# A change to a kernel

A Trainium2 kernel in raw Bass. Each change is traced through the code before it is run; then its result is given, and at the end why.

## The inputs

The reference program's inputs, by name, type and shape:

~~~text
x: float32 [1250, 512]
src: int32 [40000]
dst: int32 [40000]
L0_gnn_w_self: float32 [512, 512]
L0_gnn_w_neigh: float32 [512, 512]
L0_gnn_bias: float32 [512]
L0_gnn_gamma: float32 [512]
L0_gnn_beta: float32 [512]
L0_mix_w_qkv: float32 [512, 1536]
L0_mix_proj_mat: float32 [8, 64, 64]
L0_mix_w_proj: float32 [512, 512]
L0_mix_b_proj: float32 [512]
L0_ffn_ln_scale: float32 [512]
L0_ffn_ln_bias: float32 [512]
L0_ffn_shared_in_w: float32 [2048, 512]
L0_ffn_shared_out_w: float32 [512, 1024]
L0_ffn_shared_out_b: float32 [512]
L0_ffn_expert_in_w: float32 [2048, 512]
L0_ffn_expert_out_weight: float32 [8, 512, 1024]
L0_ffn_expert_out_bias: float32 [8, 512]
L0_ffn_group_gate_w: float32 [2, 512]
L0_ffn_expert_gate_w: float32 [8, 512]
L0_ffn_group_bias: float32 [2]
L0_ffn_expert_bias: float32 [8]
~~~

## The kernel

This version passes the check below. Parts that the changes do not touch are left out, as marked.

~~~python
from contextlib import ExitStack
import numpy as np
import concourse.bass as bass
from concourse import mybir
F32 = mybir.dt.float32
F16 = mybir.dt.float16
I32 = mybir.dt.int32
ALU = mybir.AluOpType
ACT = mybir.ActivationFunctionType
AX = mybir.AxisListType
NODES = 1250
EDGES = 40000
DIM = 512
HEADS = 8
HD = DIM // HEADS
HID = 1024
EXP = 8
EPG = 4
P = 125
TILES = NODES // P
C = DIM // 128
J = HID // 128
PAIRS = HEADS // 2
ETILES = EDGES // P
BLK = 125
NBLK = NODES // BLK
SUB = 25
SUBS = BLK // SUB
NSUB = NODES // SUB
CH = 8
KEYS = SUB * TILES
ROUNDS = ETILES // CH
EXTRA = NBLK * (ROUNDS - 1)
ITEMS = EXTRA + 1
FIX = NBLK - 1
G0 = 4
NFIX = FIX * SUBS
EW = ETILES + CH * (ROUNDS + 1)
RING = 4
KRING = 4
ROUND = 1.5 * 2.0 ** 23
EPS = 1e-5
WS = 256.0
HS = 16.0
NSLOT = 8
NSTG = 2
GROUPS = [(0, 4), (4, 4), (8, 2)]
MEANS = [(0, 1, 2), (3, 4, 5), (6, 7), (8, 9)] + [()] * 8
PARTS = [(0, 112), (112, P)]
U_V, U_PROJ, U_SELF, U_NEIGH = 0, 1, 2, 3
U_EIN, U_SIN, U_EXP = 4, 8, 12
U_SOUT = U_EXP + 2 * EXP
UNITS = U_SOUT + 2
TOPK = 2
ST = 128
NT = (TOPK * NODES - EXP) // ST + EXP
NG = NT + 1
ROWW = 2 * HID
def unit_needs(u):
    if u < NSLOT - 2:
        return None
    old = u - NSLOT
    for last, what in ((-1, ("q_mm", 3 * PAIRS)), (U_V, ("kv_mm", TILES)), (U_PROJ, ("pr_mm", TILES)), (U_NEIGH, ("gn_mm", TILES)), (U_EIN + 3, ("eh_mm", 2 * TILES)),
                       (U_SIN + 3, ("h_mm", 3 * J))):
        if old <= last:
            return what
    return "expert", (old - U_EXP) // 2
def build(nc, a, out):
    with ExitStack() as ctx:
        def sb(name, shape, dt=F32):
            return ctx.enter_context(nc.sbuf_tensor(name, shape, dt))
        def sem(name):
            return ctx.enter_context(nc.semaphore(name))
        PS = ctx.enter_context(nc.psum_tensor("banks", [128, 8, 512], F32))
        ps = [PS[:, i, :] for i in range(8)]
# ... lines 76 to 78 left out
        xT = sb("xT", [128, 2, C, NODES], F16)
        nacc, nagg = 2 * NBLK * DIM, 2 * C * NODES
        big = sb("big", [128, nacc + nagg], F16)
        W = sb("W", [128, NSLOT, 2, 2048], F16)
        stg = sb("stg", [128, NSTG, 2048])
        aggacc = big[:, 0:nacc].bitcast(F32).rearrange("p (b d) -> p b d", b=NBLK)
        qphi = big[:, 0:2 * PAIRS * NODES].bitcast(F32).rearrange("p (r n) -> p r n", r=PAIRS)
        scr = big[:, nacc:nacc + nagg].bitcast(F32)
        aggT = big[:, nacc:nacc + nagg].rearrange("p (s c n) -> p s c n", s=2, c=C)
        hT = big[:, 0:2 * J * NODES].rearrange("p (s j n) -> p s j n", s=2, j=J)
        wqk = stg[:, :, :].rearrange("p u n -> p (u n)").rearrange("p (k n) -> p k n", k=8)
        Wqp = W[:, NSLOT - 2:NSLOT, :, :].rearrange("p k s (c n) -> p s k c n", c=C)
        mscr = xnf[:, :, :].rearrange("p t d -> p (t d)")
# ... lines 92 to 100 left out
        def scr_v(t):
            return stv[:, t % 2, :].rearrange("p (r n) -> p r n", r=PAIRS)
        def attn(t):
            return mscr[0:P, 512 * (t % 2):512 * (t % 2) + 512].rearrange("p (z n) -> p z n", z=2)
        def attT(t):
            return mscr[:, 1024 + 1000 * (t % 2):2024 + 1000 * (t % 2)].bitcast(F16)[:, 0:2 * C * P].rearrange(
                "p (s c n) -> p s c n", s=2, c=C)
# ... lines 108 to 112 left out
        kvbd = sb("kvbd", [128, PAIRS, 130])
# ... lines 114 to 127 left out
        L = sb("L", [P, TILES, 10])
# ... lines 129 to 158 left out
        CT = [half16[:, z * NODES:(z + 1) * NODES].rearrange("p (t d) -> p t d", t=TILES) for z in range(2)]
# ... lines 160 to 172 left out
        h_rows = nc.dram_tensor("h_rows", (NODES, ROWW), F16).ap()
        y_rows = nc.dram_tensor("y_rows", ((NT + 2) * ST, DIM), F32).ap()
        tok_of = nc.dram_tensor("tok_of", (NG * ST, 1), I32).ap()
# ... lines 176 to 183 left out
                 "k_mm", "kv_mm", "ring_free", "k_neg", "q_neg", "k_exp", "k_rel", "v_ev", "k_rdy", "kvacc_mm", "kvbd_rdy",
                 "q_mm", "q_exp", "q_rel", "q_rdy",
                 "at_mm", "at_z", "at_rdy", "tT_mm", "tT_h", "tT_rdy", "pr_mm", "pr_add",
                 "gn_mm", "gn_cp",
                 "y_rdy", "yT_mm", "yT_a", "yT_h", "yT_rdy", "gws_rdy", "v_ones", "gate_mm", "gt_req", "gt_exp", "cnt_rdy", "cntT_mm", "cntT_ev",
                 "eh_mm", "eh_silu", "eh_f", "eh_h", "eh_l", "rt_sel", "rt_mm", "tok_zero", "etab_rdy", "slots_rdy", "tok_put", "tok_ld",
                 "g_rdy", "turned", "hg_h", "hg_l", "me_mm", "y_cp", "y_st",
                 "h_mm", "h_silu", "h_f", "h_h", "h_rdy", "so_mm", "so_add", "yg_use", "stored")
        S = {n: sem(n) for n in names}
        hr_st = [sem(f"hr_st{i}") for i in range(2)]
        g_in = [sem(f"g_in{i}") for i in range(2)]
        yg_in = [sem(f"yg_in{i}") for i in range(4)]
        stg_in = [sem(f"stg_in{i}") for i in range(NSTG)]
        block = ctx.enter_context(nc.Block())
        kvb = [ps[3], ps[5]]
        qb = [ps[0], ps[1], ps[2], ps[4]]
        turned = [PS[:, 2 * z:2 * z + 2, :].rearrange("p b (j n) -> p (b j) n", n=ST) for z in range(2)]
        sobank = [ps[i] for i in (5, 6, 7, 0, 1, 2, 3, 4)]
        def late_units(e):
            return range(U_EXP + 2 * e + 6, min(U_EXP + 2 * e + 8, UNITS))
        @block.sync
        def _(sp):
            sp.dma_start(scr[0:80, 3940:4440].bitcast(I32), a["dst"].rearrange("(p n) -> p n", p=80)).then_inc(S["ld_edges"], 16)
            for p0, p1 in PARTS:
                sp.dma_start(keyT[p0:p1, 0:ETILES].bitcast(I32), a["dstT"][p0:p1, :]).then_inc(S["ld_edges"], 16)
                sp.dma_start(scr[p0:p1, 3300:3300 + ETILES].bitcast(I32), a["srcT"][p0:p1, :]).then_inc(S["ld_edges"], 16)
            xv = a["x"].rearrange("(t p) d -> p t d", p=P)
            for g, (t0, nt) in enumerate(GROUPS):
                for p0, p1 in PARTS:
                    sp.dma_start(x[p0:p1, t0:t0 + nt, :], xv[p0:p1, t0:t0 + nt, :]).then_inc(S[f"ld_x{g}"], 16)
            sp.dma_start(wqk, a["wqkT"]).then_inc(S["ld_wqk"], 16)
            sp.wait_ge(S["pool_bd"], 1)
            for h in range(HEADS):
                r, o = h // 2, HD * (h % 2)
                sp.dma_start(projbd[o:o + HD, r, o:o + HD], a["proj_mat"][h]).then_inc(S["ld_bd"], 16)
            for z in range(2):
                sp.dma_start(ob[9 * z:9 * z + 9, :], a["ob"]).then_inc(S["ld_small"], 16)
# ... lines 221 to 241 left out
        def _(pool):
            n_ch = [0]
            def link(ins):
                n_ch[0] += 1
                ins.then_inc(S["pool_ch"], 1)
                pool.wait_ge(S["pool_ch"], n_ch[0])
# ... lines 248 to 252 left out
            g.iota(scr[0:16, 1088:1089].bitcast(I32), pattern=[[1, 1]], base=0, channel_multiplier=1).then_inc(S["iota_rdy"], 1)
            g.iota(scr[0:NBLK, 1300:1300 + EXTRA].bitcast(I32), pattern=[[1, EXTRA]], base=0, channel_multiplier=0).then_inc(S["iota_rdy"], 1)
            link(g.memset(ident[:, :], 0.0))
            link(g.memset(tri[:, :], 0.0))
# ... lines 257 to 262 left out
            g.memset(projbd[:, :, :], 0.0).then_inc(S["pool_bd"], 1)
            g.memset(kvbd[:, :, :], 0.0).then_inc(S["pool_const"], 1)
            g.memset(ones16[:, :], 1.0).then_inc(S["pool_const"], 1)
            g.iota(kbase[:, :].bitcast(I32), pattern=[[KEYS, NSUB]], base=0, channel_multiplier=0).then_inc(S["iota_rdy"], 1)
# ... lines 267 to 270 left out
            def rows_low(t):
                pool.wait_ge(S["xs_h"], t + 1)
                g.tensor_tensor(xs[:, 1, t, :], xn[:, t, :], xs[:, 0, t, :], ALU.subtract).then_inc(S["xs_l"], 1)
            def wp_low(n):
                k = (n + 4) % 8
                pool.wait_ge(S["wp_h"], n + 1)
                sl = slice((k % 4) * 128, (k % 4) * 128 + 128)
                g.tensor_tensor(Wqp[:, 1, k // 4, :, sl], wps[n].rearrange("p (c n) -> p c n", c=C), Wqp[:, 0, k // 4, :, sl],
                                ALU.subtract).then_inc(S["wp_rdy"], 1)
# ... lines 280 to 312 left out
            def gather(i):
                g.indirect_dma_start(hg[i % 2], None, h_rows, bass.IndirectOffsetOnAxis(ap=tokidx[:, i:i + 1], axis=0)
                                     ).then_inc(g_in[i % 2], 16)
            def gathered(i):
                pool.wait_ge(g_in[i % 2], 16 * (i // 2 + 1))
                pool.nop().then_inc(S["g_rdy"], 1)
# ... lines 319 to 355 left out
        def _(act):
            s = nc.scalar
            def unit(u):
                act.wait_ge(stg_in[u % NSTG], 16 * (u // NSTG + 1))
                what = unit_needs(u)
                if what and what[0] == "expert":
                    act.wait_ge(S["me_mm"], ends[what[1]] + 1)
                elif what:
                    act.wait_ge(S[what[0]], what[1])
                s.activation(W[:, u % NSLOT, 0, :], stg[:, u % NSTG, :], ACT.Copy, scale=WS).then_inc(S["w_h"], 1)
            sq = [0]
            def sqrts(t0, nt):
                sq[0] += 1
                act.wait_ge(S["sq_req"], sq[0])
                s.activation(rs[:, 1, t0:t0 + nt], rs[:, 0, t0:t0 + nt], ACT.Sqrt).then_inc(S["sq_done"], 1)
            act.wait_ge(S["pool_const"], 1)
            s.activation(ident16[:, :], ident[:, :], ACT.Copy).then_inc(S["id_rdy"], 1)
            def rows_high(t):
                act.wait_ge(S["xn_rdy"], t + 1)
                s.activation(xs[:, 0, t, :], xn[:, t, :], ACT.Copy).then_inc(S["xs_h"], 1)
            def xT_out(t):
                act.wait_ge(S["xT_mm"], t + 1)
                s.activation(xT[:, :, :, t * P:(t + 1) * P],
                             PS[:, 2 * (t % 2):2 * (t % 2) + 2, 0:C * P].rearrange("p s (c n) -> p s c n", c=C), ACT.Copy).then_inc(S["xT_rdy"], 1)
            def wp_out(n):
                act.wait_ge(S["wp_mm"], n + 1)
                s.activation(wps[n], ps[6 + n % 2][:, :], ACT.Copy, scale=WS).then_inc(S["wp_a"], 1)
            def wp_high(n):
                k = (n + 4) % 8
                act.wait_ge(S["wp_a"], n + 1)
                s.activation(Wqp[:, 0, k // 4, :, (k % 4) * 128:(k % 4) * 128 + 128],
                             wps[n].rearrange("p (c n) -> p c n", c=C), ACT.Copy).then_inc(S["wp_h"], 1)
            sqrts(*GROUPS[0])
            for t in range(4):
# ... lines 390 to 416 left out
            def counts_out(i, q):
                n = min(2, SUBS - 2 * q)
                s.activation(CT[i % 2][:, :, 2 * SUB * q:2 * SUB * q + SUB * n],
                             ps[q][:, 0:n * KEYS].rearrange("p (d t) -> p t d", t=TILES), ACT.Copy).then_inc(S["ct_rdy"], 1)
            def aggregate_out(i):
                act.wait_ge(S["agg_mm"], i + 1)
                if i == 0:
                    act.wait_ge(S["wp_rdy"], 8)
                s.activation(aggacc[0:BLK, i, :], ps[4][0:BLK, :], ACT.Copy).then_inc(S["agg_ev"], 1)
            def key_phi(t):
                o = 1024 * (t % 2)
                if t == 0:
                    act.wait_ge(S["xs_l"], TILES)
                act.wait_ge(S["k_mm"], t + 1)
                if t >= 2:
                    act.wait_ge(S["k_rdy"], t - 1)
                s.activation(mscr[0:P, o:o + 512], ps[6][0:P, :], ACT.Relu, scale=-1 / WS).then_inc(S["k_neg"], 1)
                s.activation(mscr[0:P, o + 512:o + 1024], ps[6][0:P, :], ACT.Relu, scale=1 / WS).then_inc(S["k_rel"], 1)
                act.wait_ge(S["k_neg"], t + 1)
                s.activation(mscr[0:P, o:o + 512], mscr[0:P, o:o + 512], ACT.Exp, scale=-1.0).then_inc(S["k_exp"], 1)
            def value_out(t):
                act.wait_ge(S["kv_mm"], t + 1)
                if t >= 2:
                    act.wait_ge(S["kvacc_mm"], t - 1)
                s.activation(scr_v(t)[:, :, 0:128], ps[7][0:P, :].rearrange("p (r n) -> p r n", r=PAIRS), ACT.Copy,
                             scale=1 / WS).then_inc(S["v_ev"], 1)
            for g in range(NFIX):
                i, j = g // SUBS, g % SUBS
                if j in (1, 3, 4):
                    act.wait_ge(S["oh_used"], g + 1)
                    if j == 1 and i >= 2:
                        act.wait_ge(S["agg_mm"], i - 1)
                        act.wait_ge(S["deg_a"], i - 1)
                    counts_out(i, j // 2)
                if j == 4 and i:
                    aggregate_out(i - 1)
                if g >= G0 and (g - G0) % 4 == 0 and g < G0 + 4 * TILES:
                    key_phi((g - G0) // 4)
                if g >= G0 and (g - G0) % 4 == 2 and g < G0 + 4 * TILES:
                    value_out((g - G0) // 4)
            aggregate_out(FIX - 1)
            act.wait_ge(S["tab_rdy"], 1)
            items = act.value_load(tab[0:1, 2 * ITEMS:2 * ITEMS + 1], min_val=1, max_val=ITEMS)
            with act.Fori(0, items) as i:
                for q in range(3):
                    n = min(2, SUBS - 2 * q)
                    act.wait_ge(S["x_used"], i * SUBS + min(2 * q + 2, SUBS))
                    s.activation(CT[0][:, :, 2 * SUB * q:2 * SUB * q + SUB * n],
                                 ps[q][:, 0:n * KEYS].rearrange("p (d t) -> p t d", t=TILES), ACT.Copy).then_inc(S["x_ct"], 1)
            def means_T(b):
                act.wait_ge(S["aT_mm"], b + 1)
                s.activation(aggT[:, 0, :, b * BLK:(b + 1) * BLK], ps[6 + b % 2][:, 0:C * BLK].rearrange("p (c n) -> p c n", c=C),
                             ACT.Copy).then_inc(S["aT_h"], 1)
            n = 0
            for t0, nt in GROUPS:
                for r in range(PAIRS):
                    o, w = 1024 * (n % 2), nt * P
                    act.wait_ge(S["q_mm"], n + 1)
                    if n >= 2:
                        act.wait_ge(S["q_rdy"], n - 1)
                    else:
                        act.wait_ge(S["k_rdy"], TILES)
                    s.activation(mscr[:, o:o + w], qb[n % 4][:, 0:w], ACT.Relu, scale=-1 / WS).then_inc(S["q_neg"], 1)
                    s.activation(mscr[:, o + 512:o + 512 + w], qb[n % 4][:, 0:w], ACT.Relu, scale=1 / WS).then_inc(S["q_rel"], 1)
                    act.wait_ge(S["q_neg"], n + 1)
                    s.activation(mscr[:, o:o + w], mscr[:, o:o + w], ACT.Exp, scale=-1.0).then_inc(S["q_exp"], 1)
                    for b in (range(3), range(3, NBLK))[n] if n < 2 else ():
                        means_T(b)
                    if n in (4, 8):
                        unit(n // 4)
                    n += 1
            for t in range(TILES):
                act.wait_ge(S["tT_mm"], t + 1)
                if t >= 2:
                    act.wait_ge(S["pr_mm"], t - 1)
                s.activation(attT(t)[:, 0], ps[6 + t % 2][:, 0:C * P].rearrange("p (c n) -> p c n", c=C), ACT.Copy).then_inc(S["tT_h"], 1)
                if 1 <= t <= 6:
                    unit(2 + t)
            def gnn_out(t):
                act.wait_ge(S["gn_mm"], t + 1)
                s.copy(xn[:, t, :], ps[t % 4][0:P, :]).then_inc(S["gn_cp"], 1)
            def yT_high(n):
                (t0, nt), c = GROUPS[n // C], n % C
                o, w = 512 * (n % 2), nt * P
                act.wait_ge(S["yT_mm"], n + 1)
                if n >= 2:
                    act.wait_ge(S["yT_rdy"], n - 1)
                s.activation(ysc[:, o:o + w], ps[6 + n % 2][:, 0:w], ACT.Identity, scale=lnsb[:, 0, c:c + 1],
                             bias=lnsb[:, 1, c:c + 1]).then_inc(S["yT_a"], 1)
                act.wait_ge(S["yT_a"], n + 1)
                s.activation(xT[:, 0, c, t0 * P:t0 * P + w], ysc[:, o:o + w], ACT.Copy).then_inc(S["yT_h"], 1)
            def hid_e(t, us=(0, 1)):
                for u in us:
                    n = 2 * t + u
                    act.wait_ge(S["eh_mm"], n + 1)
                    if n >= 2:
                        act.wait_ge(S["eh_f"], n - 1)
                    s.activation(mscr[0:P, 512 * u:512 * (u + 1)], ps[2 * u][0:P, :], ACT.Silu, scale=1 / WS).then_inc(S["eh_silu"], 1)
                    act.wait_ge(S["eh_f"], n + 1)
                    if t >= 2 and u == 0:
                        act.wait_ge(hr_st[t % 2], 16 * (t // 2))
                    s.activation(hrow[t % 2][:, 512 * u:512 * (u + 1)], mscr[0:P, 1024 + 512 * u:1536 + 512 * u],
                                 ACT.Copy).then_inc(S["eh_h"], 1)
            act.wait_ge(S["tok_zero"], 2)
            act.dma_start(tok_of.rearrange("(p i) o -> p (i o)", p=128), zero_i[:, :]).then_inc(S["y_st"], 16)
# ... lines 522 to 560 left out
            act.wait_ge(S["gt_req"], 1)
            s.activation(gt[:, 1], gt[:, 0], ACT.Exp).then_inc(S["gt_exp"], 1)
            for t in range(5, TILES):
                hid_e(t)
# ... lines 565 to 587 left out
            def high(i):
                act.wait_ge(S["turned"], i + 1)
                s.activation(hgT[:, bass.ds(i % 2, 1), 0].rearrange("p z j n -> p (z j) n"), turned[0], ACT.Copy).then_inc(S["hg_h"], 1)
            def result(i):
                act.wait_ge(S["me_mm"], i + 1)
                act.wait_ge(S["y_st"], 16 * i + 16)
                s.activation(yb, ps[4][:, :], ACT.Copy).then_inc(S["y_cp"], 1)
                act.wait_ge(S["y_cp"], i + 1)
                act.dma_start(y_rows[bass.ds(i * ST, ST), :], yb).then_inc(S["y_st"], 16)
# ... lines 597 to 610 left out
        def _(dve):
# ... lines 612 to 614 left out
            def link(ins):
                n_ch[0] += 1
                ins.then_inc(S["dve_ch"], 1)
                dve.wait_ge(S["dve_ch"], n_ch[0])
            def unit(u):
                dve.wait_ge(S["w_h"], u + 1)
                v.scalar_tensor_tensor(out=W[:, u % NSLOT, 1, :], in0=stg[:, u % NSTG, :], scalar=WS,
                                       in1=W[:, u % NSLOT, 0, :], op0=ALU.mult, op1=ALU.subtract).then_inc(S["w_rdy"], 1)
            sq = [0]
            def rsqrt(k, var, eps, t0, nt):
                r = [rs[:, j, t0:t0 + nt] for j in range(8)]
                link(v.tensor_scalar(r[0], var, eps, None, ALU.add))
                sq[0] += 1
                v.tensor_scalar(r[2], r[0], -0.5, None, ALU.mult).then_inc(S["sq_req"], 1)
                dve.wait_ge(S["sq_done"], sq[0])
                link(v.reciprocal(r[3], r[1]))
                link(v.tensor_tensor(r[4], r[3], r[3], ALU.mult))
                link(v.tensor_tensor(r[4], r[4], r[2], ALU.mult))
                link(v.scalar_tensor_tensor(out=r[k], in0=r[4], scalar=1.5, in1=r[3], op0=ALU.add, op1=ALU.mult))
            def stats(src, t0, nt, ready=None):
                for t in range(t0, t0 + nt):
                    if ready is not None:
                        dve.wait_ge(S[ready], t + 1)
                    ins = v.bn_stats(st[:, t, :], src[:, t, :])
                link(ins)
                for t in range(t0, t0 + nt):
                    ins = v.bn_aggr(mv[:, t, :], st[:, t, :])
                link(ins)
            def norm(g):
                t0, nt = GROUPS[g]
                dve.wait_ge(S[f"ld_x{g}"], 16 * len(PARTS))
                stats(x, t0, nt)
                rsqrt(5, mv[:, t0:t0 + nt, 1], EPS, t0, nt)
                for t in range(t0, t0 + nt):
                    v.tensor_scalar(xn[:, t, :], x[:, t, :], mv[:, t, 0:1], rs[:, 5, t:t + 1], ALU.subtract,
                                    ALU.mult).then_inc(S["xn_rdy"], 1)
# ... lines 651 to 700 left out
            def start_of(g):
                return dve.value_load(first[0:1, g:g + 1], min_val=0, max_val=ETILES)
            def keys(g, k0):
                v.tensor_tensor(srel[g % KRING], srcP[:, bass.ds(k0, CH)], kbase[:, 0:1].to_broadcast([P, CH]), ALU.add)
                v.tensor_tensor(krel[g % KRING], keyT[:, bass.ds(k0, CH)], kbase[:, g:g + 1].to_broadcast([P, CH]),
                                ALU.subtract).then_inc(S["key_rdy"], 1)
            def onehots(z, k):
                wide = [P, CH // 2, KEYS, 2]
                v.tensor_tensor(oht[z % RING], iotaK.unsqueeze(1).to_broadcast(wide),
                                krel[k].rearrange("p (a b) -> p a b", b=2).unsqueeze(2).to_broadcast(wide), ALU.is_equal)
                wide = [P, CH // 2, 128, 2]
                return v.tensor_tensor(ohp[z % RING], iotaP.unsqueeze(1).to_broadcast(wide),
                                       srel[k].rearrange("p (a b) -> p a b", b=2).unsqueeze(2).to_broadcast(wide), ALU.is_equal)
            def extras_col():
                v.tensor_scalar(rounds, rounds, -1.0, None, ALU.add).then_inc(S["ex_row"], 1)
# ... lines 716 to 729 left out
            def extras_table():
                dve.wait_ge(S["ex_sum"], 2)
                v.memset(tab[0:1, 0:1], 0)
                v.memset(tab[0:1, ITEMS:ITEMS + 1], NBLK - 1)
                v.tensor_copy(tab[0:1, 1:ITEMS], kvb[0][0:1, 0:EXTRA])
                v.tensor_copy(tab[0:1, ITEMS + 1:2 * ITEMS], kvb[1][0:1, 0:EXTRA])
                link(v.tensor_reduce(scr[0:1, 2640:2641], rounds, AX.X, ALU.add))
                v.tensor_scalar(tab[0:1, 2 * ITEMS:2 * ITEMS + 1], scr[0:1, 2640:2641], 1.0, None, ALU.add).then_inc(S["tab_rdy"], 1)
# ... lines 738 to 741 left out
            def key_sum(t):
                o = 1024 * (t % 2)
                dve.wait_ge(S["k_exp"], t + 1)
                if t >= 2:
                    dve.wait_ge(S["kvacc_mm"], t - 1)
                v.scalar_tensor_tensor(out=kph[:, t % 2, :], in0=mscr[0:P, o:o + 512], scalar=1.0, in1=mscr[0:P, o + 512:o + 1024],
                                       op0=ALU.mult, op1=ALU.add).then_inc(S["k_rdy"], 1)
            for g in range(NFIX):
                if g >= RING:
                    dve.wait_ge(S["oh_used"], g - RING + 1)
                elif g == RING - 1:
                    dve.wait_ge(S["wp_rdy"], 8)
                if g + 1 < NFIX:
                    if g + 1 >= KRING:
# ... lines 756 to 763 left out
                if g == 2:
                    dve.wait_ge(S["ex_col"], 1)
                    v.tensor_copy(scr[0:NBLK, 2632:2633], kvb[0][0:NBLK, 0:1]).then_inc(S["ex_col"], 1)
                    dve.wait_ge(S["xs_l"], TILES)
                    v.memset(stv.rearrange("p b (r n) -> p (b r) n", n=129)[:, :, 128:129], 1.0).then_inc(S["v_ones"], 1)
# ... lines 769 to 774 left out
                if g >= G0 + 2 and (g - G0) % 4 == 2 and g < G0 + 4 * TILES:
                    key_sum((g - G0) // 4)
            v.memset(aggacc[0:BLK, FIX, :], 0.0).then_inc(S["x_add"], 1)
            v.memset(cntacc[:, :], 0.0).then_inc(S["x_add"], 1)
            items = dve.value_load(tab[0:1, 2 * ITEMS:2 * ITEMS + 1], min_val=1, max_val=ITEMS)
            with dve.Fori(0, items) as i:
# ... lines 781 to 800 left out
                dve.wait_ge(S["agg_ev"], FIX)
                v.tensor_tensor(aggacc[0:BLK, bass.ds(b, 1), :], ps[4][0:BLK, :].unsqueeze(1), aggacc[0:BLK, bass.ds(b, 1), :], ALU.add).then_inc(S["x_add"], 1)
                v.tensor_tensor(cntacc[:, bass.ds(b, 1)], cntacc[:, bass.ds(b, 1)], kvb[0][0:BLK, 420:421], ALU.add).then_inc(S["x_add"], 1)
                dve.wait_ge(S["x_add"], i * 2 + 2 + 2)
            dve.wait_ge(S["deg_mm"], FIX)
            link(v.tensor_tensor(cntacc[:, 0:FIX], kvb[0][0:BLK, 400:400 + FIX], cntacc[:, 0:FIX], ALU.add))
            v.memset(tab[0:1, 0:1], 0).then_inc(S["ring_free"], 1)
            link(v.tensor_scalar(cntacc[:, :], cntacc[:, :], 1.0, None, ALU.max))
            link(v.reciprocal(cntacc[:, :], cntacc[:, :]))
            for b in range(NBLK):
                v.tensor_scalar(aggacc[0:BLK, b, :], aggacc[0:BLK, b, :], cntacc[:, b:b + 1], None, ALU.mult).then_inc(S["an_rdy"], 1)
            def means_T(b):
                dve.wait_ge(S["aT_h"], b + 1)
                v.tensor_tensor(aggT[:, 1, :, b * BLK:(b + 1) * BLK], ps[6 + b % 2][:, 0:C * BLK].rearrange("p (c n) -> p c n", c=C),
                                aggT[:, 0, :, b * BLK:(b + 1) * BLK], ALU.subtract).then_inc(S["aT_rdy"], 1)
            for b in range(NBLK):
                means_T(b)
            n = 0
            for t0, nt in GROUPS:
                for r in range(PAIRS):
                    o, w = 1024 * (n % 2), nt * P
                    dve.wait_ge(S["q_exp"], n + 1)
                    v.scalar_tensor_tensor(out=qphi[:, r, t0 * P:t0 * P + w], in0=mscr[:, o:o + w], scalar=1.0,
                                           in1=mscr[:, o + 512:o + 512 + w], op0=ALU.mult, op1=ALU.add).then_inc(S["q_rdy"], 1)
                    n += 1
                    if n in (5, 9):
                        unit(n // 4)
                    if n == 2:
                        dve.wait_ge(S["kvacc_mm"], TILES)
                        for z in range(2):
                            kv2 = kvb[z][:, 0:258].rearrange("p (r n) -> p r n", r=2)
                            for h in range(2):
                                q = slice(HD * h, HD * h + HD)
                                v.tensor_copy(kvbd[q, 2 * z:2 * z + 2, HD * h:HD * h + HD], kv2[q, :, HD * h:HD * h + HD]).then_inc(S["kvbd_rdy"], 1)
                                v.tensor_copy(kvbd[q, 2 * z:2 * z + 2, 128 + h:129 + h], kv2[q, :, 128:129]).then_inc(S["kvbd_rdy"], 1)
            def att(t):
                for z in range(2):
                    pa = ps[2 * (t % 2) + z][0:P, 0:260].rearrange("p (r n) -> p r n", r=2)
                    zz = rs[:, 6 + t % 2, 4 * z:4 * z + 4].rearrange("p (r h) -> p r h", r=2)
                    if z == 0:
                        dve.wait_ge(S["at_mm"], t + 1)
                    v.reciprocal(zz, pa[:, :, 128:130]).then_inc(S["at_z"], 1)
                for z in range(2):
                    dve.wait_ge(S["at_z"], 2 * t + z + 1)
                    if t >= 2 and z == 0:
                        dve.wait_ge(S["tT_mm"], t - 1)
                    pa = ps[2 * (t % 2) + z][0:P, 0:260].rearrange("p (r n) -> p r n", r=2)
                    zz = rs[:, 6 + t % 2, 4 * z:4 * z + 4].rearrange("p (r h) -> p r h", r=2)
                    v.tensor_tensor(attn(t)[:, z].rearrange("p (r h n) -> p r h n", r=2, h=2),
                                    pa[:, :, 0:128].rearrange("p r (h n) -> p r h n", h=2),
                                    zz.unsqueeze(3).to_broadcast([P, 2, 2, HD]), ALU.mult).then_inc(S["at_rdy"], 1)
            def attT_low(t):
                dve.wait_ge(S["tT_h"], t + 1)
                v.tensor_tensor(attT(t)[:, 1], ps[6 + t % 2][:, 0:C * P].rearrange("p (c n) -> p c n", c=C), attT(t)[:, 0],
                                ALU.subtract).then_inc(S["tT_rdy"], 1)
            def mix_add(t):
                dve.wait_ge(S["pr_mm"], t + 1)
                dve.wait_ge(S["bp_add"], t + 1)
                v.scalar_tensor_tensor(out=x[:, t, :], in0=ps[4 + t % 2][0:P, :], scalar=1 / WS, in1=x[:, t, :],
                                       op0=ALU.mult, op1=ALU.add).then_inc(S["pr_add"], 1)
            def constants():
# ... lines 862 to 874 left out
                v.scalar_tensor_tensor(out=ob16, in0=ob16, scalar=tri[0:18, 9:10], in1=ob[:, :], op0=ALU.mult, op1=ALU.add)
            dve.wait_ge(S["q_rdy"], 3 * PAIRS)
            for t in range(TILES + 2):
                if t < TILES:
# ... lines 879 to 915 left out
            def yT_low(n):
                (t0, nt), c = GROUPS[n // C], n % C
                o, w = 512 * (n % 2), nt * P
                dve.wait_ge(S["yT_h"], n + 1)
                v.tensor_tensor(xT[:, 1, c, t0 * P:t0 * P + w], ysc[:, o:o + w], xT[:, 0, c, t0 * P:t0 * P + w],
                                ALU.subtract).then_inc(S["yT_rdy"], 1)
            def hid_e(t, us=(0, 1)):
                for u in us:
                    n = 2 * t + u
                    dve.wait_ge(S["eh_silu"], n + 1)
                    if n >= 2:
                        dve.wait_ge(S["eh_l"], n - 1)
                    v.scalar_tensor_tensor(out=mscr[0:P, 1024 + 512 * u:1536 + 512 * u], in0=ps[2 * u + 1][0:P, :], scalar=HS / WS,
                                           in1=mscr[0:P, 512 * u:512 * (u + 1)], op0=ALU.mult, op1=ALU.mult).then_inc(S["eh_f"], 1)
# ... lines 930 to 960 left out
            def G(k):
                return gt[:, k]
            def bc(ap):
                return ap.to_broadcast([P, TILES, EPG])
# ... lines 965 to 1084 left out
        def _(pe):
            te = nc.tensor
            def split3(dst, lhs, rhs, n, first, last, between=None):
                for c in range(n):
                    for k, (sl, sr) in enumerate(((0, 0), (0, 1), (1, 0))):
                        ins = te.matmul(dst, lhs(sl, c), rhs(sr, c), start=(first and c == 0 and k == 0),
                                        stop=(last and c == n - 1 and k == 2))
                        if between is not None:
                            between(3 * c + k)
                return ins
            def add_bias(dst):
                te.matmul(dst, ones16[0:2, 0:P], rows16[:, :], start=True, stop=False)
            def unitv(u):
                return lambda s, c: W[:, (u + c // 4) % NSLOT, s, (c % 4) * 512:(c % 4) * 512 + 512]
            def turn_x(t):
                pe.wait_ge(S["xs_h"], t + 1)
                pe.wait_ge(S["xs_l"], t + 1)
                if t >= 2:
                    pe.wait_ge(S["xT_rdy"], t - 1)
                for s in range(2):
                    for c in range(C):
                        ins = te.matmul(ps[2 * (t % 2) + s][:, c * P:(c + 1) * P], xs[:, s, t, c * 128:(c + 1) * 128], ident16[0:P, 0:P],
                                        start=True, stop=True)
                ins.then_inc(S["xT_mm"], 1)
            def fold(n):
                k = (n + 4) % 8
                if n >= 2:
                    pe.wait_ge(S["wp_a"], n - 1)
                for c in range(C):
                    ins = te.matmul(ps[6 + n % 2][:, c * 128:(c + 1) * 128], wqk[:, k, c * 128:(c + 1) * 128], projbd[:, k % 4, :],
                                    start=True, stop=True)
                ins.then_inc(S["wp_mm"], 1)
# ... lines 1117 to 1136 left out
            def count(q, h, z, ready):
                for a in range(CH // 2):
                    for b in range(2):
                        ins = te.matmul(ps[q][:, h * KEYS:(h + 1) * KEYS], ohp[z][:, a, :, b], oht[z][:, a, :, b],
                                        start=(a == 0 and b == 0), stop=(a == CH // 2 - 1 and b == 1))
                ins.then_inc(ready, 1)
            def spread(z, ts=range(TILES)):
                for t in ts:
                    for s in range(2):
                        ins = te.matmul(ps[4][0:BLK, :], CT[z][0:P, t, :], xs[:, s, t, :], start=(t == 0 and s == 0), stop=(t == TILES - 1 and s == 1))
                return ins
            def degrees(i):
                pe.wait_ge(S["deg_rdy"], i + 1)
                te.matmul(kvb[0][0:BLK, 400 + i:401 + i], degt[i % 2], ones16[0:P, 0:1], start=(i == 0), stop=True, skip_group_check=True).then_inc(S["deg_mm"], 1)
            def xl(t):
                return lambda s, c: xT[:, s, c, t * P:(t + 1) * P]
            def kvacc(t):
                if t == 0:
                    pe.wait_ge(S["v_ones"], 1)
                    pe.wait_ge(S["tab_rdy"], 1)
                pe.wait_ge(S["k_rdy"], t + 1)
                pe.wait_ge(S["v_ev"], t + 1)
                for r in range(PAIRS):
                    ins = te.matmul(kvb[r // 2][:, (r % 2) * 129:(r % 2) * 129 + 129], kph[:, t % 2, r * 128:(r + 1) * 128],
                                    scr_v(t)[:, r, :], start=(t == 0 and r % 2 == 0), stop=(t == TILES - 1), skip_group_check=True)
                ins.then_inc(S["kvacc_mm"], 1)
            def keys_mm(t):
                if t == 0:
                    pe.wait_ge(S["wp_rdy"], 4)
                else:
                    pe.wait_ge(S["k_rel"], t)
                split3(ps[6][0:P, :], xl(t), lambda s, c: Wqp[:, s, 1, c, :], C, True, True).then_inc(S["k_mm"], 1)
            def values_mm(t):
                if t == 0:
                    pe.wait_ge(S["w_rdy"], U_V + 1)
                else:
                    pe.wait_ge(S["v_ev"], t)
                split3(ps[7][0:P, :], xl(t), unitv(U_V), C, True, True).then_inc(S["kv_mm"], 1)
            pe.wait_ge(S["xT_rdy"], TILES)
            pe.wait_ge(S["pool_const"], 6)
            pe.wait_ge(S["first_rdy"], 1)
            pe.wait_ge(S["ex_row"], 1)
            for g in range(NFIX):
# ... lines 1180 to 1184 left out
                if g == 1:
                    pe.wait_ge(S["ex_row"], 2)
                    te.matmul(kvb[0][0:NBLK, 0:1], scr[0:1, 2610:2610 + NBLK], one[0:1, 0:1], start=True, stop=True).then_inc(S["ex_col"], 1)
                if g == 3:
                    pe.wait_ge(S["ex_col"], 2)
                    te.matmul(kvb[0][0:NBLK, 0:1], tri[0:NBLK, 0:NBLK], scr[0:NBLK, 2632:2633], start=True, stop=True).then_inc(S["ex_pre"], 1)
                if g == 6:
                    pe.wait_ge(S["ex_sum"], 1)
                    te.matmul(kvb[0][0:1, 0:EXTRA], ones[0:NBLK, 0:1], mk1, start=True, stop=True)
                    te.matmul(kvb[1][0:1, 0:EXTRA], ones[0:NBLK, 0:1], mk0, start=True, stop=True).then_inc(S["ex_sum"], 1)
                if i:
                    if j == 0:
# ... lines 1197 to 1199 left out
                    part = spread((i - 1) % 2, range(2 * j, 2 * j + 2))
                    if j == SUBS - 1:
                        part.then_inc(S["agg_mm"], 1)
                        degrees(i - 1)
                if g >= G0 and (g - G0) % 4 == 0 and g < G0 + 4 * TILES:
                    keys_mm((g - G0) // 4)
                if g >= G0 and (g - G0) % 4 == 2 and g < G0 + 4 * TILES:
                    values_mm((g - G0) // 4)
                    if g > G0 + 2:
                        kvacc((g - G0) // 4 - 1)
            pe.wait_ge(S["ct_rdy"], 3 * FIX)
            pe.wait_ge(S["agg_ev"], FIX - 1)
            spread((FIX - 1) % 2).then_inc(S["agg_mm"], 1)
            degrees(FIX - 1)
            kvacc(TILES - 1)
            pe.wait_ge(S["tab_rdy"], 1)
            pe.wait_ge(S["agg_ev"], FIX)
            items = pe.value_load(tab[0:1, 2 * ITEMS:2 * ITEMS + 1], min_val=1, max_val=ITEMS)
            with pe.Fori(0, items) as i:
                for j in range(SUBS):
                    pe.wait_ge(S["x_oh"], i * SUBS + (j + 1))
                    count(j // 2, j % 2, (NFIX + j) % RING, S["x_used"])
                pe.wait_ge(S["x_ct"], i * 3 + 3)
                pe.wait_ge(S["x_add"], i * 2 + 2)
                spread(0)
                for t in range(TILES):
                    ins = te.matmul(kvb[0][0:BLK, 420:421], CT[0][0:P, t, :], ones16[0:P, 0:1], start=(t == 0), stop=(t == TILES - 1))
                ins.then_inc(S["x_mm"], 1)
            def means_T(b):
                pe.wait_ge(S["an_rdy"], b + 1)
                if b >= 2:
                    pe.wait_ge(S["aT_rdy"], b - 1)
                for c in range(C):
                    ins = te.transpose(ps[6 + b % 2][:, c * BLK:(c + 1) * BLK], aggacc[0:BLK, b, c * 128:(c + 1) * 128], ident[0:BLK, 0:BLK])
                ins.then_inc(S["aT_mm"], 1)
            pe.wait_ge(S["wp_rdy"], 8)
            n = 0
            for t0, nt in GROUPS:
                for r in range(PAIRS):
                    if n >= 4:
                        pe.wait_ge(S["q_rel"], n - 3)
                    split3(qb[n % 4][:, 0:nt * P], lambda s, c: Wqp[:, s, 0, c, r * 128:(r + 1) * 128],
                           lambda s, c: xT[:, s, c, t0 * P:(t0 + nt) * P], C, True, True).then_inc(S["q_mm"], 1)
                    for b in MEANS[n]:
                        means_T(b)
                    n += 1
            pe.wait_ge(S["kvbd_rdy"], 8)
            def att(t):
                for g, (t0, nt) in enumerate(GROUPS):
                    if t == t0:
                        pe.wait_ge(S["q_rdy"], PAIRS * (g + 1))
                if t < 2:
                    pe.wait_ge(S["q_rel"], 3 * PAIRS - 2 + 2 * t)
                if t >= 2:
                    pe.wait_ge(S["at_rdy"], 2 * (t - 1))
                for r in range(PAIRS):
                    ins = te.matmul(ps[2 * (t % 2) + r // 2][0:P, (r % 2) * 130:(r % 2) * 130 + 130],
                                    qphi[:, r, t * P:(t + 1) * P], kvbd[:, r, :], start=True, stop=True)
                ins.then_inc(S["at_mm"], 1)
            def att_turn(t):
                pe.wait_ge(S["at_rdy"], 2 * t + 2)
                if t >= 2:
                    pe.wait_ge(S["tT_rdy"], t - 1)
                for c in range(C):
                    ins = te.transpose(ps[6 + t % 2][:, c * P:(c + 1) * P], attn(t)[:, c // 2, (c % 2) * 128:(c % 2) * 128 + 128],
                                       ident[0:P, 0:P])
                ins.then_inc(S["tT_mm"], 1)
            def project(t):
                pe.wait_ge(S["tT_rdy"], t + 1)
                if t >= 2:
                    pe.wait_ge(S["pr_add"], t - 1)
                split3(ps[4 + t % 2][0:P, :], lambda s, c: attT(t)[:, s, c, :], unitv(U_PROJ), C, True, True).then_inc(S["pr_mm"], 1)
            pe.wait_ge(S["w_rdy"], U_PROJ + 1)
            for t in range(TILES + 2):
# ... lines 1274 to 1279 left out
            def gnn(t):
                if t >= 4:
                    pe.wait_ge(S["gn_cp"], t - 3)
                d = ps[t % 4][0:P, :]
                add_bias(d)
                split3(d, xl(t), unitv(U_SELF), C, False, False)
                split3(d, lambda s, c: aggT[:, s, c, t * P:(t + 1) * P], unitv(U_NEIGH), C, False, True).then_inc(S["gn_mm"], 1)
            def yT(n):
                (t0, nt), c = GROUPS[n // C], n % C
                pe.wait_ge(S["y_rdy"], t0 + nt)
                if n >= 2:
                    pe.wait_ge(S["yT_a"], n - 1)
                for t in range(t0, t0 + nt):
                    ins = te.transpose(ps[6 + n % 2][:, (t - t0) * P:(t - t0 + 1) * P], xn[:, t, c * 128:(c + 1) * 128], ident[0:P, 0:P])
                ins.then_inc(S["yT_mm"], 1)
            def gate(n):
                t, c, part = n // (2 * C), n // 2 % C, n % 2
                w = 20 - 10 * part
                ins = te.matmul(ps[5][0:P, 20 * t:20 * t + w], xl(t)(part, c), gws[:, c].rearrange("p s n -> p (s n)")[:, 0:w],
                                start=(c == 0 and part == 0), stop=(c == C - 1 and part == 1), skip_group_check=True)
                if n == 2 * C * TILES - 1:
                    ins.then_inc(S["gate_mm"], 1)
            def hid_e(t, us=(0, 1), gates=False):
                def between(m):
                    for n in (2 * m, 2 * m + 1):
                        if n < 2 * C * TILES:
                            gate(n)
                for u in us:
# ... lines 1308 to 1314 left out
                    ins.then_inc(S["eh_mm"], 1)
            pe.wait_ge(S["aT_rdy"], NBLK)
            pe.wait_ge(S["w_rdy"], U_NEIGH + 1)
            pe.wait_ge(S["gws_rdy"], 1)
# ... lines 1319 to 1367 left out
            def turn(rows):
                for s in range(2):
                    for j in range(J):
                        ins = te.matmul(turned[s][:, j, :], rows(s * HID + j * 128), ident16[:, :], start=True, stop=True)
                ins.then_inc(S["turned"], 1)
# ... lines 1373 to 1411 left out
    def rows(w):
        return np.transpose(np.reshape(w, (-1, 128, w.shape[1])), (1, 0, 2))
    def units(w):
        w = rows(w)
        return [np.reshape(w[:, c:c + 4], (128, 2048)) for c in range(0, w.shape[1], 4)]
# ... lines 1417 to 1437 left out
def kernel(**inputs):
# ... lines 1439 to 1442 left out
    for name, w in arrays(**inputs).items():
        w = np.ascontiguousarray(w)
        given[f"in_{name}"] = w
        aps[name] = nc.dram_tensor(f"in_{name}", w.shape, mybir.dt.from_np(w.dtype), kind="ExternalInput").ap()
    out = nc.dram_tensor("out_x", (NODES, DIM), F32, kind="ExternalOutput").ap()
# ... lines 1448 to 1451 left out
~~~

## The check

Each version is built for the chip and then run in the instruction-level simulator with its race detector on. The run must end, and the outputs must be finite and agree with the reference within bounds. A version can fail by a data race, a semaphore race, a deadlock, NaN or inf, wrong values, a read of memory that it has not written, or a refusal by the build. The simulator fills memory that was never written with NaN and refuses most reads of bytes that still belong to an earlier tile.

## Change 1, to the kernel above

~~~diff
--- before.py
+++ after.py
@@ -45,7 +45,9 @@
 NSLOT = 8
 NSTG = 2
 GROUPS = [(0, 4), (4, 4), (8, 2)]
-MEANS = [(0, 1, 2), (3, 4, 5), (6, 7), (8, 9)] + [()] * 8
+MEANS = [()] * 5 + [(0, 1, 2), (3, 4, 5), (6, 7), (8, 9)] + [()] * 3
+QLEAD = 4
+QUNITS = [(t0, nt, r) for t0, nt in GROUPS for r in range(PAIRS)]
 PARTS = [(0, 112), (112, P)]
 U_V, U_PROJ, U_SELF, U_NEIGH = 0, 1, 2, 3
 U_EIN, U_SIN, U_EXP = 4, 8, 12
@@ -196,7 +198,7 @@
         stg_in = [sem(f"stg_in{i}") for i in range(NSTG)]
         block = ctx.enter_context(nc.Block())
         kvb = [ps[3], ps[5]]
-        qb = [ps[0], ps[1], ps[2], ps[4]]
+        qb = [ps[6], ps[7], ps[6], ps[7]] + 2 * [ps[0], ps[1], ps[2], ps[4]]
         turned = [PS[:, 2 * z:2 * z + 2, :].rearrange("p b (j n) -> p (b j) n", n=ST) for z in range(2)]
         sobank = [ps[i] for i in (5, 6, 7, 0, 1, 2, 3, 4)]
         def late_units(e):
@@ -455,6 +457,23 @@
                 if g >= G0 and (g - G0) % 4 == 2 and g < G0 + 4 * TILES:
                     value_out((g - G0) // 4)
             aggregate_out(FIX - 1)
+            def means_T(b):
+                act.wait_ge(S["aT_mm"], b + 1)
+                s.activation(aggT[:, 0, :, b * BLK:(b + 1) * BLK], ps[6 + b % 2][:, 0:C * BLK].rearrange("p (c n) -> p c n", c=C),
+                             ACT.Copy).then_inc(S["aT_h"], 1)
+            def query_phi(n):
+                o, w = 1024 * (n % 4), QUNITS[n][1] * P
+                act.wait_ge(S["q_mm"], n + 1)
+                if n == 0:
+                    act.wait_ge(S["kvacc_mm"], TILES)
+                if n >= 4:
+                    act.wait_ge(S["q_rdy"], n - 3)
+                s.activation(mscr[:, o:o + w], qb[n][:, 0:w], ACT.Relu, scale=-1 / WS).then_inc(S["q_neg"], 1)
+                s.activation(mscr[:, o + 512:o + 512 + w], qb[n][:, 0:w], ACT.Relu, scale=1 / WS).then_inc(S["q_rel"], 1)
+                act.wait_ge(S["q_neg"], n + 1)
+                s.activation(mscr[:, o:o + w], mscr[:, o:o + w], ACT.Exp, scale=-1.0).then_inc(S["q_exp"], 1)
+            for n in range(QLEAD):
+                query_phi(n)
             act.wait_ge(S["tab_rdy"], 1)
             items = act.value_load(tab[0:1, 2 * ITEMS:2 * ITEMS + 1], min_val=1, max_val=ITEMS)
             with act.Fori(0, items) as i:
@@ -463,28 +482,12 @@
                     act.wait_ge(S["x_used"], i * SUBS + min(2 * q + 2, SUBS))
                     s.activation(CT[0][:, :, 2 * SUB * q:2 * SUB * q + SUB * n],
                                  ps[q][:, 0:n * KEYS].rearrange("p (d t) -> p t d", t=TILES), ACT.Copy).then_inc(S["x_ct"], 1)
-            def means_T(b):
-                act.wait_ge(S["aT_mm"], b + 1)
-                s.activation(aggT[:, 0, :, b * BLK:(b + 1) * BLK], ps[6 + b % 2][:, 0:C * BLK].rearrange("p (c n) -> p c n", c=C),
-                             ACT.Copy).then_inc(S["aT_h"], 1)
-            n = 0
-            for t0, nt in GROUPS:
-                for r in range(PAIRS):
-                    o, w = 1024 * (n % 2), nt * P
-                    act.wait_ge(S["q_mm"], n + 1)
-                    if n >= 2:
-                        act.wait_ge(S["q_rdy"], n - 1)
-                    else:
-                        act.wait_ge(S["k_rdy"], TILES)
-                    s.activation(mscr[:, o:o + w], qb[n % 4][:, 0:w], ACT.Relu, scale=-1 / WS).then_inc(S["q_neg"], 1)
-                    s.activation(mscr[:, o + 512:o + 512 + w], qb[n % 4][:, 0:w], ACT.Relu, scale=1 / WS).then_inc(S["q_rel"], 1)
-                    act.wait_ge(S["q_neg"], n + 1)
-                    s.activation(mscr[:, o:o + w], mscr[:, o:o + w], ACT.Exp, scale=-1.0).then_inc(S["q_exp"], 1)
-                    for b in (range(3), range(3, NBLK))[n] if n < 2 else ():
-                        means_T(b)
-                    if n in (4, 8):
-                        unit(n // 4)
-                    n += 1
+            for n in range(QLEAD, 3 * PAIRS):
+                query_phi(n)
+                for b in MEANS[n]:
+                    means_T(b)
+                if n in (5, 9):
+                    unit(n // 4)
             for t in range(TILES):
                 act.wait_ge(S["tT_mm"], t + 1)
                 if t >= 2:
@@ -813,26 +816,24 @@
                 dve.wait_ge(S["aT_h"], b + 1)
                 v.tensor_tensor(aggT[:, 1, :, b * BLK:(b + 1) * BLK], ps[6 + b % 2][:, 0:C * BLK].rearrange("p (c n) -> p c n", c=C),
                                 aggT[:, 0, :, b * BLK:(b + 1) * BLK], ALU.subtract).then_inc(S["aT_rdy"], 1)
-            for b in range(NBLK):
-                means_T(b)
-            n = 0
-            for t0, nt in GROUPS:
-                for r in range(PAIRS):
-                    o, w = 1024 * (n % 2), nt * P
-                    dve.wait_ge(S["q_exp"], n + 1)
-                    v.scalar_tensor_tensor(out=qphi[:, r, t0 * P:t0 * P + w], in0=mscr[:, o:o + w], scalar=1.0,
-                                           in1=mscr[:, o + 512:o + 512 + w], op0=ALU.mult, op1=ALU.add).then_inc(S["q_rdy"], 1)
-                    n += 1
-                    if n in (5, 9):
-                        unit(n // 4)
-                    if n == 2:
-                        dve.wait_ge(S["kvacc_mm"], TILES)
-                        for z in range(2):
-                            kv2 = kvb[z][:, 0:258].rearrange("p (r n) -> p r n", r=2)
-                            for h in range(2):
-                                q = slice(HD * h, HD * h + HD)
-                                v.tensor_copy(kvbd[q, 2 * z:2 * z + 2, HD * h:HD * h + HD], kv2[q, :, HD * h:HD * h + HD]).then_inc(S["kvbd_rdy"], 1)
-                                v.tensor_copy(kvbd[q, 2 * z:2 * z + 2, 128 + h:129 + h], kv2[q, :, 128:129]).then_inc(S["kvbd_rdy"], 1)
+            for n in range(3 * PAIRS):
+                (t0, nt, r), o = QUNITS[n], 1024 * (n % 4)
+                w = nt * P
+                dve.wait_ge(S["q_exp"], n + 1)
+                v.scalar_tensor_tensor(out=qphi[:, r, t0 * P:t0 * P + w], in0=mscr[:, o:o + w], scalar=1.0,
+                                       in1=mscr[:, o + 512:o + 512 + w], op0=ALU.mult, op1=ALU.add).then_inc(S["q_rdy"], 1)
+                for b in MEANS[n]:
+                    means_T(b)
+                if n in (6, 10):
+                    unit(n // 4)
+                if n == 3:
+                    dve.wait_ge(S["kvacc_mm"], TILES)
+                    for z in range(2):
+                        kv2 = kvb[z][:, 0:258].rearrange("p (r n) -> p r n", r=2)
+                        for h in range(2):
+                            q = slice(HD * h, HD * h + HD)
+                            v.tensor_copy(kvbd[q, 2 * z:2 * z + 2, HD * h:HD * h + HD], kv2[q, :, HD * h:HD * h + HD]).then_inc(S["kvbd_rdy"], 1)
+                            v.tensor_copy(kvbd[q, 2 * z:2 * z + 2, 128 + h:129 + h], kv2[q, :, 128:129]).then_inc(S["kvbd_rdy"], 1)
             def att(t):
                 for z in range(2):
                     pa = ps[2 * (t % 2) + z][0:P, 0:260].rearrange("p (r n) -> p r n", r=2)
@@ -1212,6 +1213,21 @@
             spread((FIX - 1) % 2).then_inc(S["agg_mm"], 1)
             degrees(FIX - 1)
             kvacc(TILES - 1)
+            def query_mm(n):
+                t0, nt, r = QUNITS[n]
+                if n == 0:
+                    pe.wait_ge(S["wp_rdy"], 8)
+                    pe.wait_ge(S["k_rel"], TILES)
+                if n == 1:
+                    pe.wait_ge(S["v_ev"], TILES)
+                if n in (2, 3):
+                    pe.wait_ge(S["q_rel"], n - 1)
+                if n >= 8:
+                    pe.wait_ge(S["q_rel"], n - 3)
+                split3(qb[n][:, 0:nt * P], lambda s, c: Wqp[:, s, 0, c, r * 128:(r + 1) * 128],
+                       lambda s, c: xT[:, s, c, t0 * P:(t0 + nt) * P], C, True, True).then_inc(S["q_mm"], 1)
+            for n in range(QLEAD):
+                query_mm(n)
             pe.wait_ge(S["tab_rdy"], 1)
             pe.wait_ge(S["agg_ev"], FIX)
             items = pe.value_load(tab[0:1, 2 * ITEMS:2 * ITEMS + 1], min_val=1, max_val=ITEMS)
@@ -1232,17 +1248,10 @@
                 for c in range(C):
                     ins = te.transpose(ps[6 + b % 2][:, c * BLK:(c + 1) * BLK], aggacc[0:BLK, b, c * 128:(c + 1) * 128], ident[0:BLK, 0:BLK])
                 ins.then_inc(S["aT_mm"], 1)
-            pe.wait_ge(S["wp_rdy"], 8)
-            n = 0
-            for t0, nt in GROUPS:
-                for r in range(PAIRS):
-                    if n >= 4:
-                        pe.wait_ge(S["q_rel"], n - 3)
-                    split3(qb[n % 4][:, 0:nt * P], lambda s, c: Wqp[:, s, 0, c, r * 128:(r + 1) * 128],
-                           lambda s, c: xT[:, s, c, t0 * P:(t0 + nt) * P], C, True, True).then_inc(S["q_mm"], 1)
-                    for b in MEANS[n]:
-                        means_T(b)
-                    n += 1
+            for n in range(QLEAD, 3 * PAIRS):
+                query_mm(n)
+                for b in MEANS[n]:
+                    means_T(b)
             pe.wait_ge(S["kvbd_rdy"], 8)
             def att(t):
                 for g, (t0, nt) in enumerate(GROUPS):
~~~

### Trace

1. Hunks in order.
 - `MEANS` moves from n=0..3 to n=5..8; `QLEAD = 4` and `QUNITS` (12 units) are new.
 - `qb` becomes 12 entries: ps[6], ps[7], ps[6], ps[7], then ps[0], ps[1], ps[2], ps[4] twice.
 - ACT: `query_phi` uses four 1024-wide `mscr` slots. Units 0..3 run before the `Fori`, 4..11 after it with the means; `unit(1)`, `unit(2)` follow n=5 and n=9.
 - DVE: the loop that ran all ten `means_T` first is removed. `qphi` writes start at n=0, means follow n=5..8, and the `kvbd` copies come at n=3.
 - PE: `query_mm` 0..3 run before the `Fori`, 4..11 after it with the means.

2. New names and bounds. `QUNITS[n]` is (t0, nt, r): n=0 gives (0,4,0), n=4 gives (4,4,0), n=11 gives (8,2,3). The highest `mscr` slot is 3072..4096. Its source `xnf` is flattened over t and d; its declaration is not printed, but `xn[:, t, :]` holds 512 columns for ten t, so 5120 columns fit. `qb` has 4+8=12 entries. Every new operand has the kind and memory of the old one. No bounds fault here.

3. Early PE units against banks. Unit 0 writes ps[6], last read by `key_phi(9)`; `pe.wait_ge(S["k_rel"], TILES)` covers the second Relu, and the first precedes it on ACT's FIFO. Unit 1 writes ps[7], covered by `v_ev` ≥ 10. Units 2 and 3 wait `q_rel` ≥ 1 and 2, the reads of units 0 and 1 in the same banks. These four are closed by those waits.

4. Can the early units deadlock? ACT unit 0 waits `q_mm` 1 and `kvacc_mm` 10; PE issues `kvacc(TILES - 1)` before `query_mm(0)`. PE unit 2 needs `q_rel` 1, which needs only those. ACT units 0..3 need no `q_rdy`, so ACT reaches its `Fori` without DVE's later part. After the `Fori`, ACT unit 4 waits `q_rdy` ≥ 1, which DVE gives after scaling. No cycle.

5. `Fori` boundary banks. Units 4, 5, 6 write ps[0], ps[1], ps[2], read by ACT's `x_ct` copies; the final trip's `x_ct` wait of i*3+3 is passed before `spread(0)`. Unit 7 writes ps[4], which DVE reads in the last trip. Before unit 7, PE runs `MEANS[5]` and so waits `an_rdy` ≥ 1, incremented after DVE left its loop. Units 8..11 reuse those banks with `q_rel` ≥ n-3: unit 8 waits 5, which is unit 4 in ps[0]. The means write ps[6] and ps[7] from b=0; ACT's reads for units 2 and 3 precede its `x_ct` increments, which PE waited for. All closed.

6. Means handshake. At n=5 PE transposes b=0, 1, 2; b=2 waits `aT_rdy` ≥ 1. DVE gives that in `means_T(0)` after its n=5 sum, which needs `q_exp` 6; ACT unit 5 needs `q_mm` 6 (already issued) and `q_rdy` 2. ACT then does `means_T(0..2)`. The loop proceeds. At n=8 PE waits `q_rel` ≥ 5, long met. No hang.

7. `mscr` slots. Unit 4 reuses slot 0 after `q_rdy` ≥ 1; unit 11 uses slot 3 after `q_rdy` ≥ 8, the sum of unit 7. DVE reads the same `1024 * (n % 4)`. Unit 0 against `key_sum`: `kvacc_mm` 10 follows `k_rdy` 10. Slots 2 and 3 overlie xn rows, whose readers for `xs_l` were all awaited in `key_phi(0)`. These are ordered.

8. What did the removed DVE loop protect? It came before any write of `qphi`. Addresses: `aggacc = big[:, 0:nacc]` with nacc = 2*10*512 = 10240 f16, that is f32 columns 0..5120, block b at 512b..512b+512. `qphi = big[:, 0:2 * PAIRS * NODES]` covers 10000 f16, f32 columns 0..5000, with row r at 1250r. They are the same bytes, and the diff leaves both definitions alone. In the old code, DVE passed `aT_h` for all ten blocks, each after `aT_mm`, before its first `qphi` write.

9. Suspicion: does DVE now write `qphi` while `aggacc` is still to be read? After the scaling, DVE goes to n=0: it waits `q_exp` ≥ 1, given before ACT's `Fori`, and writes `qphi[:, 0, 0:500]`, f32 columns 0..500. That lies within `aggacc` block 0. PE reads block 0 in `means_T(0)` after `query_mm(5)`; its wait is `pe.wait_ge(S["an_rdy"], b + 1)`, that is 1. DVE's write comes after its ten `an_rdy` increments but waits for nothing from `aT_mm`.

10. Could any other chain order them? PE between the `Fori` and `means_T(0)` runs `query_mm(4)` and `query_mm(5)`, which have no waits (n is neither below 4 nor at least 8). So PE holds no `q_rdy`, direct or through ACT. In the other direction DVE n=0 waits only for ACT's unit 0. The pair (DVE write of columns 0..500, PE read of columns 0..512 on partitions 0..125) is ordered by nothing. The engines run in parallel and synchronise only through semaphores, as the Trainium skill's architecture page states, so this is a true race.

11. Other blocks. Unit 1 writes 1250..1750, over blocks 2 and 3; unit 2 writes 2500..3000, over blocks 4 and 5; unit 3 writes 3750..4250, over blocks 7 and 8. `means_T(2)` on PE waits `aT_rdy` ≥ 1, which DVE gives after its units 0..5, so block 2 is read after being overwritten on every schedule. Blocks 4, 5, 7 and 8 meet the same. Wrong neighbour means would follow if the run went that far.

12. Weighing. The wrong means are certain but surface only in the output. The unordered pair on block 0 (and block 1 against unit 4's 500..1000) comes earlier in the run, and the race detector is on. It is there on every schedule since no semaphore links the two. The forecast is a data race in `big`, between DVE's `qphi` writes and PE's transposes of `aggacc`; finite wrong values are the alternative if it were not flagged.

Verdict before the run: it fails with a data race (chance of passing: 3 in 100).

### Result

The version failed with a data race.

~~~text
RaceCondition: Single-core race (core 0)
WRITE(big) without proper synchronization with prior op WRITE(big) which is DVE instruction #317, but this WRITE is only synchronized with DVE instructions through #316.
Prior Instruction I-3627 : DVE TensorScalarPtr wait:S[dve_ch]>=54 out=[dt.float32@big_set:[[10120, 125], [1, 512]]] in=[dt.float32@big_set:[[10120, 125], [1, 512]], dt.float32@etabs_set+1140:[[1250, 125], [1, 1]]] op0=AluOpType.mult reverse0=False op1=AluOpType.bypass reverse1=False apply_transpose=False is_tensor_scalar_addr=False is_scalar_tensor_tensor=False is_tensor_tensor_scan=False negate_second_output=False  update:S[an_rdy]++1
Current Instruction I-3638 : DVE TensorScalarPtr wait:S[q_exp]>=1 out=[dt.float32@big_set:[[10120, 128], [1, 500]]] in=[dt.float32@xn_set:[[5120, 128], [1, 500]], 1, dt.float32@xn_set+512:[[5120, 128], [1, 500]]] op0=AluOpType.mult reverse0=False op1=AluOpType.add reverse1=False apply_transpose=False is_tensor_scalar_addr=False is_scalar_tensor_tensor=True is_tensor_tensor_scan=False negate_second_output=False  update:S[q_rdy]++1
~~~

## Trying a fix

Step 9 found it: I-3638, the unit 0 sum waiting only `q_exp` ≥ 1, writes columns 0..500 of `big` over I-3627, the `an_rdy` scaling of 512 columns, likely block 0. DVE instruction #317 lies beyond the synchronised #316; `aT_h` ≥ 10 restores the order.

~~~diff
--- before.py
+++ after.py
@@ -46,5 +46,5 @@
 NSTG = 2
 GROUPS = [(0, 4), (4, 4), (8, 2)]
-MEANS = [()] * 5 + [(0, 1, 2), (3, 4, 5), (6, 7), (8, 9)] + [()] * 3
+MEANS = [()] * 4 + [(0, 1, 2), (3, 4, 5), (6, 7), (8, 9)] + [()] * 4
 QLEAD = 4
 QUNITS = [(t0, nt, r) for t0, nt in GROUPS for r in range(PAIRS)]
@@ -483,8 +483,8 @@
                     s.activation(CT[0][:, :, 2 * SUB * q:2 * SUB * q + SUB * n],
                                  ps[q][:, 0:n * KEYS].rearrange("p (d t) -> p t d", t=TILES), ACT.Copy).then_inc(S["x_ct"], 1)
+            for b in range(NBLK):
+                means_T(b)
             for n in range(QLEAD, 3 * PAIRS):
                 query_phi(n)
-                for b in MEANS[n]:
-                    means_T(b)
                 if n in (5, 9):
                     unit(n // 4)
@@ -817,4 +817,6 @@
                 v.tensor_tensor(aggT[:, 1, :, b * BLK:(b + 1) * BLK], ps[6 + b % 2][:, 0:C * BLK].rearrange("p (c n) -> p c n", c=C),
                                 aggT[:, 0, :, b * BLK:(b + 1) * BLK], ALU.subtract).then_inc(S["aT_rdy"], 1)
+            for b in range(NBLK):
+                means_T(b)
             for n in range(3 * PAIRS):
                 (t0, nt, r), o = QUNITS[n], 1024 * (n % 4)
@@ -823,6 +825,4 @@
                 v.scalar_tensor_tensor(out=qphi[:, r, t0 * P:t0 * P + w], in0=mscr[:, o:o + w], scalar=1.0,
                                        in1=mscr[:, o + 512:o + 512 + w], op0=ALU.mult, op1=ALU.add).then_inc(S["q_rdy"], 1)
-                for b in MEANS[n]:
-                    means_T(b)
                 if n in (6, 10):
                     unit(n // 4)
~~~

DVE passes `aT_h` for all ten blocks before any `qphi` write, so scaling and transposes are ordered ahead of it. ACT finishes the means before unit 4 waits for `q_rdy`. PE issues them after units 4 to 7, before unit 8 waits for `q_rel` 5, so no cycle forms. Units 0 to 3 stay early in four slots. The main risk is a left-out user of the wider `mscr` range; the handshakes themselves look sound. Chance of passing: 86 in 100.

The patched version passed the check.

The run confirms that the patched version builds, ends without a race and agrees with the reference; it was not run on a chip. The patch cures the fault. It gives up interleaving the means with units 5 to 8 on ACT and DVE, and holds every `qphi` sum until ten `aT_h`. No hunk was tested alone. "Step 9 found it" goes too far: step 9 pairs the sum with PE's read, while the message pairs two DVE writes.

## Why change 1 failed

The rule is that a later DVE write to bytes that an earlier DVE instruction wrote needs a wait, direct or through other engines, or an explicit drain, that proves the earlier write complete, even though both are DVE instructions. It comes from the message. The Trainium skill's page on VectorE gives the like rule for a read after a write on that engine with no semaphore between them.

Before the change, the DVE loop of `means_T` protected these lines: its tenth `aT_h` wait follows `aT_mm`, which follows PE's `an_rdy` waits. That chain covers both the scalings and the transposes of `aggacc`.

`MEANS` has to move as well. PE's `query_mm(8)` waits for `q_rel` 5, which ACT now gives only after all ten means, so a block left at n=8 would block both engines (not run).

The failing version also lets `qphi` overwrite blocks before PE transposes them, so a chip would compute wrong neighbour means (not run).

The trace in hindsight. Steps 8 to 10 decided it: the shared bytes and the missing wait after the removed DVE loop. The recount agrees with 5120 against 5000 f32 columns, row stride 1250, and blocks 2 and 3, 4 and 5, 7 and 8 hit by units 1, 2 and 3. The pair named first differs: the message has DVE against DVE, while steps 10 and 12 named DVE against PE.

Step 9 is false where it says "DVE's write comes after its ten `an_rdy` increments": only issue order holds, since no wait covers the scalings, of which the message names the first. The DVE to PE pair and the overwritten means of step 11 never showed in the run. The patched version has neither, since its DVE waits for `aT_h` 10 first.

To carry over. When a loop is moved or removed ahead of writes to an aliased buffer, list what its waits proved for both the other engines and the same engine's own earlier writes, and check that something still proves it before the new first write.
